# Cross-attention with routed low-rank adaptation, layer norm and graph layers

A Trainium2 kernel in raw Bass, and a series of changes to it. Each change is traced through the code, then its result is given.

Each engine walks its own step list (`PE_STEPS`, `ACT_STEPS`, `SP_STEPS` and others); a step word names a kind, where needed a batch and an index and, for the PE steps that open an output, its PSUM banks. The helper `after` turns a step's place among its kind into a semaphore count, and these counts order the engines against each other. For each of four batches the kernel computes attention over 64 context points, with the softmax shift carried in `q_stack` rows 96 to 99, then a layer norm, and then eight graph units that update `points`. Many products are formed from high and low parts, so one such sum is collected in PSUM by several matmuls without `start` after a first one with it. The last unit's `points` rows are stored by SP, which ends by waiting on `stored`.

## The inputs

The reference program's inputs, by name, type and shape:

~~~text
x: float32 [4, 256, 512]
ctx_4096: float32 [4, 64, 512]
fside_BxSxS_0: float32 [4, 256, 256]
mask_BxS2_ik0: int32 [4, 64]
L0_xattn_lora_B: float32 [8, 512, 64]
L0_xattn_router_W: float32 [8, 512]
L0_xattn_router_b: float32 [8]
L1_xattn_Wq: float32 [512, 512]
L1_xattn_bq: float32 [512]
L1_xattn_Wk: float32 [512, 512]
L1_xattn_bk: float32 [512]
L1_xattn_Wv: float32 [512, 512]
L1_xattn_bv: float32 [512]
L1_xattn_Wo: float32 [512, 512]
L1_xattn_bo: float32 [512]
L1_xattn_ln_g: float32 [512]
L1_xattn_ln_b: float32 [512]
~~~

## The kernel

This version passes the check below. Parts that the changes do not touch are left out, as marked.

~~~python
from contextlib import ExitStack
import concourse.bass as bass
from concourse import mybir
ALU = mybir.AluOpType
ACT = mybir.ActivationFunctionType
F32 = mybir.dt.float32
F32R = mybir.dt.float32r
BF16 = mybir.dt.bfloat16
I32 = mybir.dt.int32
U32 = mybir.dt.uint32
AX_X = mybir.AxisListType.X
P = 128
B, S, H = 4, 256, 512
V = 64
NH, HD = 32, 16
NE, R = 8, 64
KC = H // P
ST = S // P
HC = P // HD
NBLK, LAYERS = 4, 2
UNITS = NBLK * LAYERS
TOPK = 8
SLOPE = 0.01
LORA_SCALE = 32.0 / R
QK_SCALE = HD ** -0.5
MASKED = -1e30
TAKEN = -2.0 ** 127
TAKEN_SCALE = -2.0 ** -119
TAKEN_BIAS = -255.0
NAN_LIMIT = 1e4
LN_EPS = 1e-5
PART = 2 * HD
STACKED = 3 * PART + 4
BANKS = 8
BANK = 512
WARM_UP = 5
POOL_LN = ()
LOADS = "xyz0 ctxT x0 loraB wk xyz1 x1 small wq wv wo"
PE_STEPS = """
# ... lines 40 to 49 left out
gd0_1 at3_2 at3_3 wa1_1:1,6,1 wb1_1 wc1_1 adjT2:4,5 dist3_1:7 wd1_1 wa0_2:3,2,0 wb0_2 wc0_2 norm3:0,1 wd0_2 ga1_1:7,6
gb1_1 gc1_1 gd1_1 ga0_2:2,0 gb0_2 gc0_2 gd0_2 wa2_0:6,1,1 wa1_2:7,3,0 wb1_2 wb2_0 wc1_2 wd1_2 wc2_0 rows3:0,2 oa3 ob3
oc3 ga1_2:6,7 gb1_2 gc1_2 gd1_2 wd2_0 wa0_3:0,4,0 wb0_3 wc0_3 wd0_3 ga2_0:7,5 gb2_0 gc2_0 gd2_0 dist3_2:2 dist3_3:3
wa1_3:6,1,1 wb1_3 wc1_3 ga0_3:5,4 wd1_3 gb0_3 gc0_3 gd0_3 adjT3:2,3 wa3_0:1,7,0 wb3_0 wc3_0 ga1_3:2,5 gb1_3 wd3_0
gc1_3 gd1_3 ga3_0:3,4 gb3_0 gc3_0 wa0_4:0,6,0 gd3_0 wb0_4 wc0_4 wd0_4 wa2_1:3,4,1 wb2_1 wc2_1 wd2_1 ga0_4:7,5 gb0_4
wa3_1:1,3,0 gc0_4 gd0_4 ga2_1:6,2 gb2_1 gc2_1 gd2_1 wb3_1 wc3_1 wd3_1 wa1_4:0,4,1 wb1_4 wc1_4 ga3_1:3,1 gb3_1 wd1_4
gc3_1 gd3_1 wa2_2:5,2,0 wb2_2 wc2_2 wd2_2 ga1_4:1,3 gb1_4 gc1_4 gd1_4 wa3_2:7,6,1 wb3_2 wc3_2 wd3_2 ga2_2:4,0 gb2_2
gc2_2 gd2_2 ga3_2:7,2 gb3_2 gc3_2 gd3_2 wa1_5:4,6,1 wb1_5 wc1_5 wd1_5 wa2_3:0,2,0 wb2_3 wc2_3 ga1_5:3,6 wd2_3 gb1_5
gc1_5 gd1_5 ga2_3:1,0 gb2_3 gc2_3 wa3_3:4,2,1 wb3_3 wc3_3 wd3_3 gd2_3 wa1_6:7,1,0 wb1_6 wc1_6 wd1_6 ga3_3:5,6 gb3_3
gc3_3 gd3_3 wa2_4:0,2,1 wb2_4 wc2_4 wd2_4 ga1_6:1,4 gb1_6 wa3_4:7,5,0 wb3_4 ga2_4:2,3 gc1_6 gd1_6 wc3_4 wd3_4 gb2_4
gc2_4 gd2_4 ga3_4:4,6 gb3_4 gc3_4 gd3_4 wa0_5:0,3,1 wb0_5 wc0_5 wd0_5 wa2_5:2,4,0 wb2_5 wc2_5 ga0_5:1,7 wd2_5 gb0_5
gc0_5 gd0_5 wa3_5:3,5,1 wb3_5 wc3_5 wd3_5 ga2_5:0,7 gb2_5 gc2_5 gd2_5 wa0_6:5,4,0 wb0_6 wc0_6 wd0_6 ga3_5:6,2 gb3_5
gc3_5 gd3_5 wa2_6:3,1,1 wb2_6 wc2_6 wd2_6 ga0_6:2,0 gb0_6 gc0_6 gd0_6 wa3_6:6,4,0 wb3_6 wc3_6 wd3_6 ga2_6:7,5 gb2_6
gc2_6 gd2_6 ga3_6:1,0 wa0_7:3,4,0 wb0_7 wc0_7 wd0_7 gb3_6 gc3_6 gd3_6 wa2_7:5,7,1 wb2_7 wc2_7 wd2_7 ga0_7:2,0 gb0_7
gc0_7 ga2_7:3,4 gb2_7 gc2_7 gd2_7 wa3_7:5,6,1 wb3_7 wc3_7 wd3_7 wa1_7:2,3,0 wb1_7 wc1_7 wd1_7 ga3_7:1,5 gb3_7 gd0_7
gc3_7 gd3_7 ga1_7:3,7 gb1_7 gc1_7 gd1_7
"""
ACT_STEPS = """
sq0 low0 rE0 lbh wqh low1 mh0_0 rE1 mh0_1 kh kb0 sq1 woh mh1_0 adjC0 xh0_0 mh1_1 xh0_1 sq2 qh0_0 xb0_0 qf0_0 qh0_1
xb0_1 qf0_1 xh1_0 low2 adjC1 xh1_1 rE2 kb1 qh1_0 sh0 qf1_0 xb1_1 low3 mh2_0 mh2_1 vb0 qh1_1 qf1_1 rE3 xb1_0 ex0_0
ex0_1 ex0_2 ex0_3 xh2_0 xh2_1 kb2 ac0_0 ac0_1 qh2_0 sh1 ah0_0 qh2_1 ah0_1 xb2_0 qf2_0 mh3_1 qf2_1 xb2_1 mh3_0 vb1
ex1_0 dev0 ex1_1 kb3 sh2 ex1_2 xh3_0 ex1_3 xh3_1 fh ph0_0 ac1_1 ac1_0 vb2 qf3_0 qh3_0 ph0_1 qf3_1 ah1_0 qh3_1 xb3_0
uh0_0 uh0_1 ah1_1 ex2_0 ex2_1 dev1 sq3 ex2_2 ph1_1 ex2_3 sh3 ph1_0 xb3_1 ph0_3 ph0_2 ac2_1 ac2_0 uh1_1 ah2_0 vb3
uh0_2 ah2_1 uh1_0 uh0_3 ex3_0 dev2 ex3_1 ex3_2 ph1_3 ph1_2 ph0_4 ex3_3 ac3_0 ac3_1 ph0_5 uh1_2 uh1_3 uh0_4 ph2_0
ah3_0 uh0_5 ph2_1 ah3_1 ph1_4 ph1_5 uh1_5 ph0_6 uh1_4 uh2_0 adjC2 ph0_7 uh2_1 dev3 ph1_7 uh0_7 ph1_6 uh0_6 uh1_7
ph3_0 uh1_6 ph3_1 adjC3 uh3_0 ph2_2 ph0_9 uh3_1 ph0_8 ph2_3 uh0_8 ph3_2 uh0_9 uh2_2 ph1_8 ph3_3 uh2_3 ph1_9 uh3_3
uh3_2 ph2_4 uh1_9 uh1_8 ph2_5 uh2_5 ph3_5 ph3_4 ph1_10 uh2_4 uh3_4 uh3_5 ph1_11 ph2_6 ph0_10 ph2_7 ph0_11 uh1_11
uh1_10 uh2_7 uh2_6 ph3_7 ph3_6 ph1_12 ph1_13 uh3_6 ph2_8 uh3_7 uh1_12 uh1_13 ph2_9 ph3_8 uh2_8 ph3_9 uh2_9 uh3_8
uh3_9 ph2_11 ph2_10 ph1_15 uh0_10 uh0_11 ph3_10 ph3_11 uh2_10 uh2_11 ph0_12 ph0_13 uh3_10 uh3_11 ph2_13 uh0_12 uh0_13
ph2_12 uh2_13 ph3_13 uh2_12 ph3_12 ph0_15 uh3_12 ph0_14 uh3_13 ph2_15 ph2_14 ph1_14 uh0_14 uh0_15 uh2_14 ph3_15
uh2_15 ph3_14 uh3_14 uh3_15 uh1_15 uh1_14
"""
DVE_STEPS = """
# ... lines 83 to 102 left out
POOL_STEPS = """
# ... lines 104 to 109 left out
SP_STEPS = """
kst ld_xyz2 ks0 ld_x2 qsh0 qs0 ld_x3 sd0 qsh1 qs1 ks1 sd1 ld_fs qsh2 qs2 sd2 ks2 ld_xyz3 qsh3 sd3 ks3 qs3
"""
def steps_of(text):
    steps = []
    for word in text.split():
        name, _, where = word.partition(":")
        kind = name.rstrip("0123456789_")
        b, _, i = name[len(kind):].partition("_")
        steps.append((kind, int(b or 0), int(i or 0), tuple(int(k) for k in where.split(",") if k)))
    return steps
def xattn_graph_kernel(nc, xT, ctx, ctxT, mask, maskT, fsideT, lora_BT, router_WT, router_b,
# ... lines 122 to 146 left out
    with stack:
        def sb(name, shape, dt=F32, where=stack):
            return where.enter_context(nc.sbuf_tensor(name, shape, dt))
        def sem(name):
            return stack.enter_context(nc.semaphore(name))
        def under(*tensors):
            with ExitStack() as early:
                return [sb(name, shape, dt, early) for name, shape, dt in tensors]
# ... lines 155 to 220 left out
        def fb(name, shape, dt=F32):
            return sb(name, shape, dt, front)
# ... lines 223 to 256 left out
        psum = [stack.enter_context(nc.psum_tensor(f"slot{k}", [P, 2 * BANK], F32)) for k in range(BANKS // 2)]
# ... lines 258 to 301 left out
        near_ready = sem("near_ready")
        max_ready = sem("max_ready")
        shift_lo = sem("shift_lo")
        inv_ready = sem("inv_ready")
        att_ready = sem("att_ready")
        att_lo_ready = sem("att_lo_ready")
        var_ready = sem("var_ready")
        scale_ready = sem("scale_ready")
        centered = sem("centered")
        ln_dve = sem("ln_dve")
        fs_lo_ready = sem("fs_lo_ready")
        p_full_ready = sem("p_full_ready")
        u_lo_ready = sem("u_lo_ready")
        points_ready = sem("points_ready")
        sq_ready = sem("sq_ready")
        low_ready = sem("low_ready")
        lge_ready = sem("lge_ready")
        mixT_hi_ready = sem("mixT_hi_ready")
        x1_hi_ready = sem("x1_hi_ready")
        x_bo_ready = sem("x_bo_ready")
        q_ready = sem("q_ready")
        q_hi_ready = sem("q_hi_ready")
        k_hi_ready = sem("k_hi_ready")
        loraB_hi_ready = sem("loraB_hi_ready")
        wq_hi_ready = sem("wq_hi_ready")
        adj_copied = sem("adj_copied")
        shift_hi = sem("shift_hi")
        v_blk_ready = sem("v_blk_ready")
        prob_ready = sem("prob_ready")
        att_read = sem("att_read")
        att_hi_ready = sem("att_hi_ready")
# ... lines 333 to 345 left out
        wq_lo_ready = sem("wq_lo_ready")
        wo_lo_ready = sem("wo_lo_ready")
        k_blk_ready = sem("k_blk_ready")
        diag_ready = sem("diag_ready")
        half_ready = sem("half_ready")
        q_lo_ready = sem("q_lo_ready")
        adj_ready = sem("adj_ready")
        ln_pool = sem("ln_pool")
        p_lo_ready = sem("p_lo_ready")
        k_stored = sem("k_stored")
        k_stacked = sem("k_stacked")
        q_hi_stacked = sem("q_hi_stacked")
        q_lo_stacked = sem("q_lo_stacked")
        shift_stacked = sem("shift_stacked")
        stored = sem("stored")
        def after(eng, signal, kind, b=0, i=0, each=1):
            eng.wait_ge(signal, each * (nth[kind, b, i] + 1))
        def loaded(eng, name, count=1):
            eng.wait_ge(loads[name], 16 * count)
        def wait_ln(eng, b):
            if b in POOL_LN:
                after(eng, ln_pool, "pln", b)
            else:
                after(eng, ln_dve, "ln", b)
        def chain(eng, step):
            count = [0]
            def link(ins):
                count[0] += 1
                ins.then_inc(step, 1)
                eng.wait_ge(step, count[0])
            return link
        def flat(x, pattern="p c n -> p (c n)"):
            return x[:].rearrange(pattern)
        def half_of(x, i):
            return x[:, 2 * i:2 * i + 2].rearrange("p c n -> p (c n)")
        def unit(kind, n):
            return steps_by_kind[kind][n]
        def bank(kind, b, i=0, part=0):
            k = banks_of[kind, b, i][part]
            return psum[k // 2][:, (k % 2) * BANK:(k % 2 + 1) * BANK]
        def both_banks(kind, b, i=0):
            return psum[banks_of[kind, b, i][0] // 2]
        k_bounce = [nc.dram_tensor(f"k_{part}_bounce", (KC, P, B, V), F32, kind="Internal").ap()
                    for part in ("hi", "lo")]
        block = stack.enter_context(nc.Block())
        @block.sync
        def _(sp):
            def load(dst, src, name):
                sp.dma_start(dst, src).then_inc(loads[name], 16)
            def chunks(w):
                return w.rearrange("(c p) n -> p c n", p=P)
            def load_x(b):
                src = xT.rearrange("(c p) (b s) -> b p c s", p=P, b=B)[b]
                for c in range(0, KC, 2):
                    load(x_in[b % 2][:, c:c + 2], src[:, c:c + 2], f"x{b}_{c // 2}")
            def load_xyz(b):
                load(xyz[b][0:V, :], ctx[b], f"xyz{b}")
                load(xyz_n[b][0:V, :], ctx[b], f"xyz{b}")
# ... lines 404 to 430 left out
            for name in LOADS.split():
                load_first(name)
            def stack_queries(part, q, signal):
                for j in range(HC // 2):
                    sp.dma_start(q_stack[PART * part:PART * (part + 1), j::HC // 2, :].bitcast(F32),
                                 q[PART * j:PART * (j + 1)].bitcast(F32)).then_inc(signal, 16)
            for kind, b, i, _ in sp_steps:
                if kind == "ld_xyz":
                    after(sp, dist_done, "dist", 2 if b == 3 else 0, 3)
                    load_xyz(b)
                elif kind == "ld_x":
                    after(sp, x1_ready, "nan", b - 2, 0)
                    after(sp, x1_ready, "nan", b - 2, 1)
                    load_x(b)
                elif kind == "kst":
                    for n, (part, ready, count) in enumerate(((kT_hi, k_hi_ready, KC), (kT_lo, k_lo_ready, KC))):
                        sp.wait_ge(ready, count)
                        sp.dma_start(k_bounce[n].rearrange("c p b v -> p c (b v)"), part[:].bitcast(F32))\
                            .then_inc(k_stored, 16)
                elif kind == "ks":
                    if b == 0:
                        sp.wait_ge(k_stored, 32)
                        sp.wait_ge(k_stack_zero, 1)
                    else:
                        after(sp, weights_done, "w", b - 1, KC - 1)
                    for part, which in enumerate((0, 1, 0)):
                        for a in range(2):
                            row = PART * part + HD * a
                            src = k_bounce[which].rearrange("c (j a d) b v -> b a d (c j) v", a=2, d=HD)[b, a]
                            sp.dma_start(k_stack[row:row + HD, :, a, :].bitcast(F32), src).then_inc(k_stacked, 16)
                elif kind == "qsh":
                    after(sp, q_hi_ready, "qh", b, 0, each=2)
                    after(sp, q_hi_ready, "qh", b, 1, each=2)
                    if b >= 1:
                        after(sp, weights_done, "w", b - 1, KC - 1)
                    else:
                        sp.wait_ge(values_done, 1)
                        sp.wait_ge(keys_done, 1)
                    stack_queries(0, q_hi, q_hi_stacked)
                    stack_queries(1, q_hi, q_hi_stacked)
                elif kind == "qs":
                    after(sp, q_lo_ready, "ql", b, 0)
                    after(sp, q_lo_ready, "ql", b, 1)
                    stack_queries(2, q_lo, q_lo_stacked)
                elif kind == "sd":
                    after(sp, shift_hi, "sh", b)
                    after(sp, shift_lo, "sl", b)
                    if b >= 1:
                        after(sp, weights_done, "w", b - 1, KC - 1)
                    sp.dma_start(q_stack[3 * PART:STACKED].bitcast(F32), shiftT[:].bitcast(F32))\
                        .then_inc(shift_stacked, 16)
                elif kind == "ld_fs":
                    after(sp, update_done, "uc", B - 1)
                    load(fs_raw[:], fsideT.rearrange("k (c p) o -> p k c o", p=P), "fs")
            for b, i in steps_by_kind["pt"]:
                if i // 2 == UNITS - 1:
                    after(sp, points_ready, "pt", b, i)
                    sp.dma_start(out[b, P * (i % 2):P * (i % 2 + 1), :], points[:, b, i % 2]).then_inc(stored, 16)
            sp.wait_ge(stored, 2 * 16 * B)
        @block.tensor
        def _(pe):
            def mm(dst, lhsT, rhs, start, stop):
                return pe.matmul(dst, lhsT, rhs, start=start, stop=stop, skip_group_check=True)
            def split_products(ps, w_hi, w_lo, y_hi, y_lo, rows, cols):
                for c in cols:
                    for step, (w, y) in enumerate(((w_hi, y_hi), (w_lo, y_hi), (w_hi, y_lo))):
                        for k in rows:
                            last = mm(ps(c), w[:, k, c * P:(c + 1) * P], y[:, k, :], step == k == 0 and c % 2 == 0,
                                      step == 2 and k == KC - 1)
                return last
            def wait_read(kind, b, i, part):
                if kind == "lora":
                    after(pe, low_ready, "low", b)
                elif kind == "router":
                    after(pe, mix_ready, "rB", b, each=ST)
                elif kind == "mixed":
                    after(pe, mixT_lo_ready, "ml", b, part)
                elif kind == "ua":
                    after(pe, raw_ready, "raw", b, part)
                elif kind == "qa":
                    after(pe, q_ready, "qf", b, part, each=2)
                    after(pe, q_hi_ready, "qh", b, part, each=2)
                elif kind == "keys":
                    pe.wait_ge(k_lo_ready, KC)
# ... lines 515 to 544 left out
            def cols_of(kind, b, i=0):
                return lambda c: bank(kind, b, i, c // 2)[:, (c % 2) * S:(c % 2 + 1) * S]
# ... lines 547 to 550 left out
            for kind, b, i, _ in pe_steps:
# ... lines 552 to 563 left out
                elif kind == "mb":
                    pe.wait_ge(ones_ready, 1)
                    pe.wait_ge(mask_row_ready, 1)
                    mm(bank("mb", b)[:, 0:B * V], ones_row[:], mask_row[:], True, True).then_inc(mask_spread, 1)
                elif kind == "keys":
                    ps = both_banks("keys", b)
# ... lines 570 to 592 left out
                elif kind == "dist":
                    loaded(pe, f"xyz{b}", 2)
                    after(pe, sq_ready, "sq", b)
                    pe.wait_ge(dve_consts, 2)
                    mm(bank("dist", b, i), xyz[b][:, i * P:(i + 1) * P], xyz_n[b], True, True).then_inc(dist_done, 1)
                elif kind == "adjT":
                    pe.wait_ge(idents, 2)
# ... lines 600 to 640 left out
                elif kind == "rows":
                    after(pe, x_bo_ready, "xb", b, 0, each=2)
                    after(pe, x_bo_ready, "xb", b, 1, each=2)
                    for t in range(ST):
                        for k in range(KC):
                            pe.matmul(bank("rows", b, 0, t)[:, k * P:(k + 1) * P], x_bo[b][:, k, t * P:(t + 1) * P],
                                      ident[:], start=k == 0, stop=False, is_transpose=True, skip_group_check=True)
                elif kind == "sc":
                    ps = both_banks("sc", b, i)
                    after(pe, q_hi_ready, "qh", b, i % 2, each=2)
                    after(pe, k_blk_ready, "kb", b, each=2 * KC)
                    t = i // 2
                    for j in range(2):
                        c = 2 * (i % 2) + j
                        last = mm(ps[:, j * H:(j + 1) * H], q_hi[:, c, t * P:(t + 1) * P],
                                  k_blk_hi[:, c].rearrange("p h v -> p (h v)"), True, True)
                    last.then_inc(scores_done, 1)
                elif kind == "shift":
                    ps = bank("shift", b)
                    for n in range(4):
                        after(pe, max_ready, "mx", b, n)
                    for t in range(ST):
                        last = pe.transpose(ps[0:NH, t * P:(t + 1) * P], shift[:, t, :], ident[:])
                    last.then_inc(shift_done, 1)
                elif kind == "w":
                    ps = both_banks("w", b, i)
                    after(pe, k_stacked, "ks", b, each=6 * 16)
                    after(pe, q_hi_stacked, "qsh", b, each=2 * (HC // 2) * 16)
                    after(pe, q_lo_stacked, "qs", b, each=(HC // 2) * 16)
                    after(pe, shift_stacked, "sd", b, each=16)
                    for j in range(4):
                        pair = 4 * ((j + i) % KC) + j
                        last = mm(ps[:, j * S:(j + 1) * S],
                                  k_stack[0:STACKED, pair].rearrange("p h v -> p (h v)"), q_stack[0:STACKED, pair, :],
                                  True, True)
                    last.then_inc(weights_done, 1)
                elif kind == "at":
                    pe.wait_ge(blk_consts, 2)
                    after(pe, v_blk_ready, "vb", b, each=2)
                    after(pe, prob_ready, "ex", b, i)
                    ps, sums = both_banks("at", b), bank("at", b, 0, 2)
                    for j in range(4):
                        c = (j + i) % KC
                        mm(ps[PART * j:PART * (j + 1), c * S:(c + 1) * S], v_blk[:, 4 * c + j, :],
                           probT[:, i % 2, j * S:(j + 1) * S], True, True)
                    for j in range(4):
                        c = (j + i) % KC
                        last = mm(sums[PART * c:PART * (c + 1), 0:S], sum_cols[:, j, :],
                                  probT[:, i % 2, j * S:(j + 1) * S], i == 0, i == KC - 1)
                    last.then_inc(attend_done, 1)
                elif kind == "norm":
# ... lines 692 to 694 left out
                    for c in (0, 2, 1, 3):
                        rows = slice(2 * PART * (c // 2), 2 * PART * (c // 2 + 1))
                        last = mm(ps[:, c * S:(c + 1) * S], row_of[rows, c % 2, :], inv_sums[rows, :], True, True)
                    last.then_inc(norm_done, 1)
                elif kind in ("oa", "ob", "oc"):
# ... lines 700 to 702 left out
                    for t in {"oa": (0, 1), "ob": (0,), "oc": (1,)}[kind]:
                        for k in (0, 1) if kind == "oa" else (2, 3):
                            for step, (aa, ww) in enumerate(((att_hi, wo_hi), (att_hi, wo_lo), (att_lo, wo_hi))):
                                last = mm(bank("rows", b, 0, t), aa[:, k, t * P:(t + 1) * P], ww[:, k, :],
                                          False, step == 2 and k == KC - 1)
                    if kind == "ob":
                        last.then_inc(half_output, 1)
                    elif kind == "oc":
                        last.then_inc(output_done, 1)
                elif kind == "wa":
                    after(pe, p_hi_ready, "ph", b, 2 * i)
                    pe.wait_ge(fs_lo_ready, 1)
                    cols = cols_of("wa", b, i)
                    for m in range(KC):
                        for ww in (fs_hi, fs_lo):
                            mm(cols(m), p_hi[b][:, m * P:(m + 1) * P], ww[:, i % NBLK, 0, :],
                               ww is fs_hi and m % 2 == 0, False)
                elif kind == "wb":
                    after(pe, p_lo_ready, "pl", b, 2 * i)
                    after(pe, p_hi_ready, "ph", b, 2 * i + 1)
                    cols = cols_of("wa", b, i)
                    for m in range(KC):
                        mm(cols(m), p_lo[b][:, m * P:(m + 1) * P], fs_hi[:, i % NBLK, 0, :], False, False)
                    for m in range(KC):
                        for ww in (fs_hi, fs_lo):
                            mm(cols(m), p_hi[b][:, H + m * P:H + (m + 1) * P], ww[:, i % NBLK, 1, :], False, False)
                elif kind in ("wc", "wd"):
                    after(pe, p_lo_ready, "pl", b, 2 * i + 1)
                    cols = cols_of("wa", b, i)
                    for m in (0, 1) if kind == "wc" else (2, 3):
                        last = mm(cols(m), p_lo[b][:, H + m * P:H + (m + 1) * P], fs_hi[:, i % NBLK, 1, :], False, True)
                    last.then_inc(wp_half if kind == "wc" else wp_done, 1)
                elif kind in ("ga", "gb"):
                    if kind == "ga":
                        after(pe, adj_ready, "diag", b)
                    after(pe, u_hi_ready, "uh", b, 2 * i + (kind == "gb"))
                    for o in range(ST):
                        for m in (0, 1) if kind == "ga" else (2, 3):
                            mm(bank("ga", b, i, o), u_hi[:, u_buf[b, i], m, o * P:(o + 1) * P], adj[:, b, m, :],
                               m == 0, False)
                elif kind in ("gc", "gd"):
                    o = 0 if kind == "gc" else 1
                    after(pe, u_lo_ready, "ul", b, 2 * i)
                    after(pe, u_lo_ready, "ul", b, 2 * i + 1)
                    for m in range(KC):
                        last = mm(bank("ga", b, i, o), u_lo[:, u_buf[b, i], m, o * P:(o + 1) * P],
                                  adj[:, b, m, :], False, m == KC - 1)
                    last.then_inc(spread_half if kind == "gc" else spread_done, 1)
        @block.scalar
        def _(act):
            act.dma_start(mask_row_i[:], mask.rearrange("b v -> (b v)").unsqueeze(0)).then_inc(loads["mask_all"], 16)
            act.dma_start(a_router[:, :, R:R + NE], router_WT.rearrange("(c p) n -> p c n", p=P))\
               .then_inc(loads["routerW"], 16)
            act.dma_start(rb_all[:], router_b.unsqueeze(0).broadcast_to([P, NE])).then_inc(loads["rb"], 16)
            for kind, b, i, _ in act_steps:
                if kind == "sq":
                    loaded(act, f"xyz{b}", 2)
                    act.activation(xyz_n[b][V:P, :], xyz_n[b][0:V, :], ACT.Square).then_inc(sq_ready, 1)
                elif kind == "lbh":
                    loaded(act, "loraB")
# ... lines 763 to 818 left out
                elif kind == "qh":
# ... lines 820 to 822 left out
                    else:
                        after(act, scores_done, "sc", b - 1, i)
                        after(act, scores_done, "sc", b - 1, i + 2)
                        after(act, q_hi_stacked, "qsh", b - 1, each=2 * (HC // 2) * 16)
                        after(act, q_lo_ready, "ql", b - 1, i)
                    after(act, query_done if i else query_half, "qc" if i else "qb", b)
# ... lines 829 to 839 left out
                elif kind == "kb":
                    if b >= 1:
                        after(act, scores_done, "sc", b - 1, 3)
                    else:
                        act.wait_ge(k_blk_zero, 1)
                        act.wait_ge(half_ready, 1)
                    act.wait_ge(k_hi_ready, KC)
                    for j in range(KC):
                        rows = slice(PART * j, PART * (j + 1))
                        for a in range(2):
                            act.activation(k_blk_hi[rows, :, 2 * j + a, :],
                                           kT_hi[rows, :, b * V:(b + 1) * V].bitcast(F32), ACT.Copy,
                                           scale=half_col[rows, a:a + 1]).then_inc(k_blk_ready, 1)
                elif kind == "sh":
                    if b >= 1:
                        after(act, shift_stacked, "sd", b - 1, each=16)
                    after(act, shift_done, "shift", b)
                    act.activation(shiftT[0:NH, :], bank("shift", b)[0:NH, 0:S], ACT.Copy)\
                       .then_inc(shift_hi, 1)
                elif kind == "vb":
                    if b == 0:
                        act.wait_ge(blk_consts, 1)
                        act.wait_ge(v_ready, 1)
                    else:
                        after(act, attend_done, "at", b - 1, KC - 1)
                    rows = (b % 2) * V
                    src = v_rows[rows:rows + V, b // 2].rearrange("p (j i d) -> p j i d", i=2, d=HD)
                    for half in range(2):
                        act.activation(v_blk[half * V:(half + 1) * V, :, HD * half:HD * (half + 1)],
                                       src[:, :, half], ACT.Copy).then_inc(v_blk_ready, 1)
                elif kind == "ex":
# ... lines 871 to 927 left out
        def _(pool):
# ... lines 929 to 952 left out
            pool.wait_ge(idents, 2)
            def low_part(lo, full, hi, parts, ready):
                n = lo.shape[1] // parts
                for k in range(parts):
                    cut = slice(k * n, (k + 1) * n)
                    pool.tensor_tensor(lo[:, cut], full[:, cut], hi[:, cut].bitcast(F32), ALU.subtract)\
                        .then_inc(ready, 1)
            for kind, b, i, _ in pool_steps:
                if kind == "zk":
# ... lines 962 to 1019 left out
        def _(dve):
# ... lines 1021 to 1025 left out
            for kind, b, i, _ in dve_steps:
# ... lines 1027 to 1084 left out
                elif kind in ("rA", "rB"):
# ... lines 1086 to 1093 left out
                    else:
# ... lines 1095 to 1097 left out
                        for t in range(ST):
                            dve.scalar_tensor_tensor(mix[:, t], tiles[:, t, 0:R].unsqueeze(1).broadcast_to([P, NE, R]),
                                                     inv[:, t:t + 1],
                                                     lge[:, t].unsqueeze(2).broadcast_to([P, NE, R]),
                                                     ALU.mult, ALU.mult).then_inc(mix_ready, 1)
                elif kind == "ml":
                    after(dve, mixT_hi_ready, "mh", b, i)
# ... lines 1105 to 1137 left out
                elif kind == "sl":
                    after(dve, shift_hi, "sh", b)
                    dve.tensor_tensor(shiftT[NH:2 * NH, :], bank("shift", b)[0:NH, 0:S],
                                      shiftT[0:NH, :].bitcast(F32), ALU.subtract).then_inc(shift_lo, 1)
                elif kind == "rc":
                    after(dve, attend_done, "at", b, KC - 1)
# ... lines 1144 to 1150 left out
                elif kind == "dv":
                    after(dve, att_read, "ac", b, i)
                    after(dve, norm_done, "norm", b)
                    dve.tensor_tensor(half_of(attT, i), half_of(attT, i), both_banks("norm", b)[:, i * BANK:(i + 1) * BANK],
                                      ALU.mult).then_inc(att_ready, 1)
                elif kind == "al":
                    after(dve, att_hi_ready, "ah", b, i)
# ... lines 1158 to 1163 left out
                elif kind == "rd":
# ... lines 1165 to 1168 left out
                    dve.scalar_tensor_tensor(to_norm[:, b], mean_var[:, b, :, 0], -1.0, rstd[:, b],
                                             ALU.mult, ALU.mult).then_inc(scale_ready, 1)
                elif kind == "ce":
                    loaded(dve, "ln", 2)
                    after(dve, var_ready, "st", b, i)
                    dve.scalar_tensor_tensor(points[:, b, i], bank("rows", b, 0, i), mean_var[:, b, i, 0:1], g_all[:],
                                             ALU.subtract, ALU.mult).then_inc(centered, 1)
                elif kind == "ln":
                    after(dve, dev_ready, "dev", b)
# ... lines 1178 to 1180 left out
                    for t in range(ST):
                        last = dve.scalar_tensor_tensor(points[:, b, t], points[:, b, t], rstd[:, b, t:t + 1],
                                                        b_all[:], ALU.mult, ALU.add)
                    last.then_inc(ln_dve, 1)
                elif kind == "fl":
# ... lines 1186 to 1188 left out
                elif kind == "lk":
# ... lines 1190 to 1193 left out
                        after(dve, x1_ready, "nan", B - 1, 1)
                    if i < 2:
                        wait_ln(dve, b)
                    else:
                        after(dve, points_ready, "pt", b, i - 2)
                    pts = points[:, b, i % 2]
                    dve.scalar_tensor_tensor(p_full[:, p_buf[b, i]], pts, SLOPE, pts, ALU.mult, ALU.max)\
                       .then_inc(p_full_ready, 1)
                elif kind == "ul":
                    u = u_buf[b, i // 2]
                    after(dve, u_hi_ready, "uh", b, i)
                    dve.tensor_tensor(half_of(u_lo[:, u], i % 2), bank("wa", b, i // 2, i % 2),
                                      half_of(u_hi[:, u], i % 2).bitcast(F32), ALU.subtract).then_inc(u_lo_ready, 1)
                elif kind == "pt":
                    pts = points[:, b, i % 2]
                    after(dve, spread_done if i % 2 else spread_half, "gd" if i % 2 else "gc", b, i // 2)
                    dve.scalar_tensor_tensor(pts, bank("ga", b, i // 2, i % 2), 1.0 / (TOPK + 1), pts,
                                             ALU.mult, ALU.add).then_inc(points_ready, 1)
def kernel(**inputs):
    import numpy as np
    import concourse.bacc as bacc
    from concourse.bass_utils import run_bass_kernel_spmd
    a = {k: np.asarray(v) for k, v in inputs.items()}
    ctx = a["ctx_4096"]
    arrays = {
        "xT": a["x"].reshape(B * S, H).T,
        "ctx": ctx,
        "ctxT": ctx.reshape(B * V, H).T,
        "mask": a["mask_BxS2_ik0"],
        "maskT": a["mask_BxS2_ik0"].T,
        "fsideT": a["fside_BxSxS_0"].transpose(0, 2, 1),
# ... lines 1225 to 1233 left out
    arrays = {k: np.ascontiguousarray(v) for k, v in arrays.items()}
    nc = bacc.Bacc("TRN2", target_bir_lowering=False, num_devices=1)
    args = [nc.dram_tensor(f"in_{k}", v.shape, mybir.dt.from_np(v.dtype), kind="ExternalInput").ap()
            for k, v in arrays.items()]
    out = nc.dram_tensor("out_points", (B, S, H), F32, kind="ExternalOutput").ap()
    xattn_graph_kernel(nc, *args, out)
    r = run_bass_kernel_spmd(nc, [{f"in_{k}": v for k, v in arrays.items()}], core_ids=[0])
    return r.results[0]["out_points"]
~~~

## The check

Each version is built for the chip and then run in the instruction-level simulator with its race detector on. The run must end, and the outputs must be finite and agree with the reference within bounds. A version can fail by a data race (a PSUM bank conflict among them), a semaphore race, a deadlock, NaN or inf, wrong values, a read of memory that it has not written, or a refusal by the build. The simulator fills memory that was never written with NaN and refuses most reads of bytes that still belong to an earlier tile.

## Change 1, to the kernel above

This one passes the check and is taken as given; a later change starts from it.

~~~diff
--- before.py
+++ after.py
@@ -358,6 +358,10 @@
         q_lo_stacked = sem("q_lo_stacked")
         shift_stacked = sem("shift_stacked")
         stored = sem("stored")
+        tail = steps_by_kind["pt"][-1]
+        tail_cols = (slice(0, H // 2), slice(H // 2, H))
+        def tail_half(part):
+            return bank("ga", tail[0], UNITS - 1, 1 + part)[:, 0:H // 2]
         def after(eng, signal, kind, b=0, i=0, each=1):
             eng.wait_ge(signal, each * (nth[kind, b, i] + 1))
         def loaded(eng, name, count=1):
~~~

## Change 2, to the kernel above

~~~diff
--- before.py
+++ after.py
@@ -314,6 +314,8 @@
         u_lo_ready = sem("u_lo_ready")
         points_ready = sem("points_ready")
         sq_ready = sem("sq_ready")
+        tail_spread = sem("tail_spread")
+        tail_ready = sem("tail_ready")
         low_ready = sem("low_ready")
         lge_ready = sem("lge_ready")
         mixT_hi_ready = sem("mixT_hi_ready")
@@ -358,6 +360,8 @@
         q_lo_stacked = sem("q_lo_stacked")
         shift_stacked = sem("shift_stacked")
         stored = sem("stored")
+        tail = steps_by_kind["pt"][-1]
+        tail_cols = (slice(0, H // 2), slice(H // 2, H))
         def after(eng, signal, kind, b=0, i=0, each=1):
             eng.wait_ge(signal, each * (nth[kind, b, i] + 1))
         def loaded(eng, name, count=1):
@@ -483,10 +487,15 @@
                     after(sp, update_done, "uc", B - 1)
                     load(fs_raw[:], fsideT.rearrange("k (c p) o -> p k c o", p=P), "fs")
             for b, i in steps_by_kind["pt"]:
-                if i // 2 == UNITS - 1:
+                if (b, i) == tail:
+                    for part, cols in enumerate(tail_cols):
+                        sp.wait_ge(tail_ready, part + 1)
+                        sp.dma_start(out[b, P * (i % 2):P * (i % 2 + 1), cols], points[:, b, i % 2, cols])\
+                          .then_inc(stored, 16)
+                elif i // 2 == UNITS - 1:
                     after(sp, points_ready, "pt", b, i)
                     sp.dma_start(out[b, P * (i % 2):P * (i % 2 + 1), :], points[:, b, i % 2]).then_inc(stored, 16)
-            sp.wait_ge(stored, 2 * 16 * B)
+            sp.wait_ge(stored, 2 * 16 * B + 16)
         @block.tensor
         def _(pe):
             def mm(dst, lhsT, rhs, start, stop):
@@ -744,6 +753,13 @@
                     o = 0 if kind == "gc" else 1
                     after(pe, u_lo_ready, "ul", b, 2 * i)
                     after(pe, u_lo_ready, "ul", b, 2 * i + 1)
+                    if (b, 2 * i + o) == tail:
+                        for cols in tail_cols:
+                            for m in range(KC):
+                                last = mm(bank("ga", b, i, o)[:, cols], u_lo[:, u_buf[b, i], m, o * P:(o + 1) * P],
+                                          adj[:, b, m, cols], False, m == KC - 1)
+                            last.then_inc(tail_spread, 1)
+                        continue
                     for m in range(KC):
                         last = mm(bank("ga", b, i, o), u_lo[:, u_buf[b, i], m, o * P:(o + 1) * P],
                                   adj[:, b, m, :], False, m == KC - 1)
@@ -1206,6 +1222,13 @@
                                       half_of(u_hi[:, u], i % 2).bitcast(F32), ALU.subtract).then_inc(u_lo_ready, 1)
                 elif kind == "pt":
                     pts = points[:, b, i % 2]
+                    if (b, i) == tail:
+                        for part, cols in enumerate(tail_cols):
+                            dve.wait_ge(tail_spread, part + 1)
+                            dve.scalar_tensor_tensor(pts[:, cols], bank("ga", b, i // 2, i % 2)[:, cols],
+                                                     1.0 / (TOPK + 1), pts[:, cols], ALU.mult, ALU.add)\
+                               .then_inc(tail_ready, 1)
+                        continue
                     after(dve, spread_done if i % 2 else spread_half, "gd" if i % 2 else "gc", b, i // 2)
                     dve.scalar_tensor_tensor(pts, bank("ga", b, i // 2, i % 2), 1.0 / (TOPK + 1), pts,
                                              ALU.mult, ALU.add).then_inc(points_ready, 1)
~~~

The last `pt` step's low-part matmuls, vector update and store are split into two column halves, paced by the new semaphores `tail_spread` and `tail_ready`. Two things are to be checked: whether the DVE read of the first half is kept apart from the PE writes of the second half in the same PSUM bank, and whether every remaining wait on `spread_done`, `points_ready` and `stored` is reached.

`ga1_7:3,7` is the last spread step, so its second output, finished by `gd1_7`, lies in bank 7: `psum[3]`, columns 512 to 1023. In the tail branch the PE adds four low-part matmuls into columns 0:256 of that bank, the fourth with `last.then_inc(tail_spread, 1)`, and goes straight on to four matmuls into columns 256:512. The DVE passes `dve.wait_ge(tail_spread, part + 1)` at count 1 and reads columns 0:256. Count 1 covers the first four matmuls and none of the next four, and the PE loop has no wait between the halves.

The Trainium skill's PSUM page forbids two engines in one bank and quadrant at once, even at disjoint columns. Both use partitions 0 to 127, so the DVE read races with the PE writes in bank 7.

The counts do close. The other 31 `gd` steps supply what their `pt` steps ask of `spread_done`. `lk` asks `points_ready` for no `pt` index above 13. `stored` receives 7 · 16 + 2 · 16 = 144, equal to `2 * 16 * B + 16`.

Verdict: it fails with a data race.

Result: the version failed with a data race.

~~~text
PsumBankConflict: PSUM bank conflict (core 0): DVE READ(slot3) and the earlier PE WRITE(slot3) both use PSUM bank 7, partitions 0-31, and nothing orders them: the earlier instruction is PE instruction #2210 and engine DVE is only synchronized with PE instructions through #2206. Two engines may not access one 2048-byte PSUM bank within the same 32-partition quadrant at the same time, reads included and whether or not their bytes overlap (here partitions 0-127 on PE and 0-127 on DVE): the bank is one single-ported RAM per partition and the hardware does not arbitrate. On trn2 the NEFF runs to completion and NRT reports TRAINIUM_NC_ERROR_TYPE_PSUM_COLLISION (NRT_EXEC_COMPLETED_WITH_ERR, code 1004), a colliding read can return corrupted data and a colliding Activation or DVE write is mostly dropped; measured for every pairing of a PE write, an Activation read or write and a DVE read or write in one block, clean across quadrants and across banks. Order the two with a semaphore wait, or put them on different banks. (neuron-cc's scheduler fences such pairs, in a pass concourse does not run; Tile serializes the accesses to each PSUM bank.)
[cut]
~~~

## Change 3, to the kernel above

~~~diff
--- before.py
+++ after.py
@@ -473,12 +473,12 @@
                     after(sp, q_lo_ready, "ql", b, 1)
                     stack_queries(2, q_lo, q_lo_stacked)
                 elif kind == "sd":
-                    after(sp, shift_hi, "sh", b)
-                    after(sp, shift_lo, "sl", b)
                     if b >= 1:
                         after(sp, weights_done, "w", b - 1, KC - 1)
-                    sp.dma_start(q_stack[3 * PART:STACKED].bitcast(F32), shiftT[:].bitcast(F32))\
-                        .then_inc(shift_stacked, 16)
+                    for part, ready, step in ((0, shift_hi, "sh"), (1, shift_lo, "sl")):
+                        after(sp, ready, step, b)
+                        sp.dma_start(q_stack[3 * PART + 2 * part:3 * PART + 2 * part + 2].bitcast(F32),
+                                     shiftT[NH * part:NH * (part + 1), :].bitcast(F32)).then_inc(shift_stacked, 16)
                 elif kind == "ld_fs":
                     after(sp, update_done, "uc", B - 1)
                     load(fs_raw[:], fsideT.rearrange("k (c p) o -> p k c o", p=P), "fs")
@@ -852,7 +852,7 @@
                                            scale=half_col[rows, a:a + 1]).then_inc(k_blk_ready, 1)
                 elif kind == "sh":
                     if b >= 1:
-                        after(act, shift_stacked, "sd", b - 1, each=16)
+                        after(act, shift_stacked, "sd", b - 1, each=32)
                     after(act, shift_done, "shift", b)
                     act.activation(shiftT[0:NH, :], bank("shift", b)[0:NH, 0:S], ACT.Copy)\
                        .then_inc(shift_hi, 1)
~~~

The copy of `shiftT` into `q_stack` becomes two copies, one per half, each adding 16 to `shift_stacked`, and the ACT wait in `sh` now counts 32 per batch. Two things are to be checked: whether the ACT wait in `sh` covers both reads of `shiftT`, and whether the PE wait before the `w` matmuls covers both writes of `q_stack`.

ACT's `sh` for batch b ≥ 1 waits for 32 · b. Each batch's two copies add 16 + 16, and batch b's own copies start only behind its `shift_hi`, which `sh` raises. So 32 · b needs both copies of every earlier batch, and both reads of `shiftT` are over before ACT rewrites it. That place holds.

The PE still has `after(pe, shift_stacked, "sd", b, each=16)`, which for batch 0 asks for 16. SP issues the copy into `q_stack` rows 96:98 after `shift_hi` and the copy into rows 98:100 after `shift_lo`, without waiting for the first to complete, so both can be in flight. The Trainium skill's DMA page says that completion is not first in, first out, and that increments of two copies sharing a semaphore can fill each other's count.

A value of 16 therefore does not say which copy has landed. The `w` matmuls of batch 0 read `q_stack[0:STACKED, pair, :]`, all 100 rows, while one pair of rows may be missing. Either copy can meet the wait: a semaphore race on `shift_stacked`.

Verdict: it fails with a semaphore race.

Result: the version failed with a semaphore race.

~~~text
SemaphoreRace: PE (I-733) waits for semaphore $225 shift_stacked >= 16, which can be met by SP (I-116) (incremented it to 16) and also by SP (I-118) (incremented it to 32): on hardware the wait may pass after either.
~~~

## Change 4, on top of change 1

This one passes the check and is taken as given; some later changes start from it.

~~~diff
--- before.py
+++ after.py
@@ -62,7 +62,7 @@
 gc3_5 gd3_5 wa2_6:3,1,1 wb2_6 wc2_6 wd2_6 ga0_6:2,0 gb0_6 gc0_6 gd0_6 wa3_6:6,4,0 wb3_6 wc3_6 wd3_6 ga2_6:7,5 gb2_6
 gc2_6 gd2_6 ga3_6:1,0 wa0_7:3,4,0 wb0_7 wc0_7 wd0_7 gb3_6 gc3_6 gd3_6 wa2_7:5,7,1 wb2_7 wc2_7 wd2_7 ga0_7:2,0 gb0_7
 gc0_7 ga2_7:3,4 gb2_7 gc2_7 gd2_7 wa3_7:5,6,1 wb3_7 wc3_7 wd3_7 wa1_7:2,3,0 wb1_7 wc1_7 wd1_7 ga3_7:1,5 gb3_7 gd0_7
-gc3_7 gd3_7 ga1_7:3,7 gb1_7 gc1_7 gd1_7
+gc3_7 gd3_7 ga1_7:3,7,4 gb1_7 gc1_7 gd1_7
 """
 ACT_STEPS = """
 sq0 low0 rE0 lbh wqh low1 mh0_0 rE1 mh0_1 kh kb0 sq1 woh mh1_0 adjC0 xh0_0 mh1_1 xh0_1 sq2 qh0_0 xb0_0 qf0_0 qh0_1
@@ -314,6 +314,8 @@
         u_lo_ready = sem("u_lo_ready")
         points_ready = sem("points_ready")
         sq_ready = sem("sq_ready")
+        tail_spread = sem("tail_spread")
+        tail_ready = sem("tail_ready")
         low_ready = sem("low_ready")
         lge_ready = sem("lge_ready")
         mixT_hi_ready = sem("mixT_hi_ready")
@@ -487,10 +489,15 @@
                     after(sp, update_done, "uc", B - 1)
                     load(fs_raw[:], fsideT.rearrange("k (c p) o -> p k c o", p=P), "fs")
             for b, i in steps_by_kind["pt"]:
-                if i // 2 == UNITS - 1:
+                if (b, i) == tail:
+                    for part, cols in enumerate(tail_cols):
+                        sp.wait_ge(tail_ready, part + 1)
+                        sp.dma_start(out[b, P * (i % 2):P * (i % 2 + 1), cols], points[:, b, i % 2, cols])\
+                          .then_inc(stored, 16)
+                elif i // 2 == UNITS - 1:
                     after(sp, points_ready, "pt", b, i)
                     sp.dma_start(out[b, P * (i % 2):P * (i % 2 + 1), :], points[:, b, i % 2]).then_inc(stored, 16)
-            sp.wait_ge(stored, 2 * 16 * B)
+            sp.wait_ge(stored, 2 * 16 * B + 16)
         @block.tensor
         def _(pe):
             def mm(dst, lhsT, rhs, start, stop):
@@ -742,12 +749,24 @@
                     after(pe, u_hi_ready, "uh", b, 2 * i + (kind == "gb"))
                     for o in range(ST):
                         for m in (0, 1) if kind == "ga" else (2, 3):
+                            if (b, 2 * i + o) == tail:
+                                for part, cols in enumerate(tail_cols):
+                                    mm(tail_half(part), u_hi[:, u_buf[b, i], m, o * P:(o + 1) * P], adj[:, b, m, cols],
+                                       m == 0, False)
+                                continue
                             mm(bank("ga", b, i, o), u_hi[:, u_buf[b, i], m, o * P:(o + 1) * P], adj[:, b, m, :],
                                m == 0, False)
                 elif kind in ("gc", "gd"):
                     o = 0 if kind == "gc" else 1
                     after(pe, u_lo_ready, "ul", b, 2 * i)
                     after(pe, u_lo_ready, "ul", b, 2 * i + 1)
+                    if (b, 2 * i + o) == tail:
+                        for part, cols in enumerate(tail_cols):
+                            for m in range(KC):
+                                last = mm(tail_half(part), u_lo[:, u_buf[b, i], m, o * P:(o + 1) * P],
+                                          adj[:, b, m, cols], False, m == KC - 1)
+                            last.then_inc(tail_spread, 1)
+                        continue
                     for m in range(KC):
                         last = mm(bank("ga", b, i, o), u_lo[:, u_buf[b, i], m, o * P:(o + 1) * P],
                                   adj[:, b, m, :], False, m == KC - 1)
@@ -1210,6 +1229,13 @@
                                       half_of(u_hi[:, u], i % 2).bitcast(F32), ALU.subtract).then_inc(u_lo_ready, 1)
                 elif kind == "pt":
                     pts = points[:, b, i % 2]
+                    if (b, i) == tail:
+                        for part, cols in enumerate(tail_cols):
+                            dve.wait_ge(tail_spread, part + 1)
+                            dve.scalar_tensor_tensor(pts[:, cols], tail_half(part),
+                                                     1.0 / (TOPK + 1), pts[:, cols], ALU.mult, ALU.add)\
+                               .then_inc(tail_ready, 1)
+                        continue
                     after(dve, spread_done if i % 2 else spread_half, "gd" if i % 2 else "gc", b, i // 2)
                     dve.scalar_tensor_tensor(pts, bank("ga", b, i // 2, i % 2), 1.0 / (TOPK + 1), pts,
                                              ALU.mult, ALU.add).then_inc(points_ready, 1)
~~~

## Change 5, to the kernel above

~~~diff
--- before.py
+++ after.py
@@ -473,12 +473,12 @@
                     after(sp, q_lo_ready, "ql", b, 1)
                     stack_queries(2, q_lo, q_lo_stacked)
                 elif kind == "sd":
-                    after(sp, shift_hi, "sh", b)
-                    after(sp, shift_lo, "sl", b)
                     if b >= 1:
                         after(sp, weights_done, "w", b - 1, KC - 1)
-                    sp.dma_start(q_stack[3 * PART:STACKED].bitcast(F32), shiftT[:].bitcast(F32))\
-                        .then_inc(shift_stacked, 16)
+                    for part, ready, step in ((0, shift_hi, "sh"), (1, shift_lo, "sl")):
+                        after(sp, ready, step, b)
+                        sp.dma_start(q_stack[3 * PART + 2 * part:3 * PART + 2 * part + 2].bitcast(F32),
+                                     shiftT[NH * part:NH * (part + 1), :].bitcast(F32)).then_inc(shift_stacked, 16)
                 elif kind == "ld_fs":
                     after(sp, update_done, "uc", B - 1)
                     load(fs_raw[:], fsideT.rearrange("k (c p) o -> p k c o", p=P), "fs")
@@ -667,7 +667,7 @@
                     after(pe, k_stacked, "ks", b, each=6 * 16)
                     after(pe, q_hi_stacked, "qsh", b, each=2 * (HC // 2) * 16)
                     after(pe, q_lo_stacked, "qs", b, each=(HC // 2) * 16)
-                    after(pe, shift_stacked, "sd", b, each=16)
+                    after(pe, shift_stacked, "sd", b, each=32)
                     for j in range(4):
                         pair = 4 * ((j + i) % KC) + j
                         last = mm(ps[:, j * S:(j + 1) * S],
@@ -852,7 +852,7 @@
                                            scale=half_col[rows, a:a + 1]).then_inc(k_blk_ready, 1)
                 elif kind == "sh":
                     if b >= 1:
-                        after(act, shift_stacked, "sd", b - 1, each=16)
+                        after(act, shift_stacked, "sd", b - 1, each=32)
                     after(act, shift_done, "shift", b)
                     act.activation(shiftT[0:NH, :], bank("shift", b)[0:NH, 0:S], ACT.Copy)\
                        .then_inc(shift_hi, 1)
~~~

The copy of `shiftT` into `q_stack` becomes two copies, one per half, and the waits on `shift_stacked` in the PE and ACT streams count 32 per batch. Two things are to be checked: whether the two copies together fill the same `q_stack` rows with the same values as the single copy, and whether every wait on `shift_stacked` requires both copies of its batch to have landed.

`shiftT` has 2 · 32 = 64 rows: ACT's `sh` writes 0:32 and DVE's `sl` writes 32:64. A `q_stack` row holds 16 pairs of 256 columns, so the single copy put row r at `q_stack` row 96 + r // 16, pair r % 16. Part 0 now takes rows 0:32 to 96:98 after `shift_hi`, and part 1 takes rows 32:64 to 98:100 after `shift_lo`: the same mapping. While part 0 is in flight `sl` writes only rows 32:64, which part 0 does not read. Both copies still follow `weights_done` of the previous batch.

Each batch adds 2 · 16 = 32. The PE asks for 32 · (b + 1) before `w`, and batch b + 1's copies are held behind `weights_done` of batch b, so that count needs both copies of batch b. ACT's `sh` asks for 32 · b, and batch b's copies start behind the `shift_hi` that `sh` raises, so both earlier reads of `shiftT` are over. `sl` follows `sh` through `shift_hi`, which protects rows 32:64 as well.

Verdict: it passes the check.

Result: the version passed the check.

## Change 6, on top of change 4

~~~diff
--- before.py
+++ after.py
@@ -749,11 +749,6 @@
                     after(pe, u_hi_ready, "uh", b, 2 * i + (kind == "gb"))
                     for o in range(ST):
                         for m in (0, 1) if kind == "ga" else (2, 3):
-                            if (b, 2 * i + o) == tail:
-                                for part, cols in enumerate(tail_cols):
-                                    mm(tail_half(part), u_hi[:, u_buf[b, i], m, o * P:(o + 1) * P], adj[:, b, m, cols],
-                                       m == 0, False)
-                                continue
                             mm(bank("ga", b, i, o), u_hi[:, u_buf[b, i], m, o * P:(o + 1) * P], adj[:, b, m, :],
                                m == 0, False)
                 elif kind in ("gc", "gd"):
~~~

The branch that sent the tail's high-part matmuls in `ga` and `gb` to `tail_half` is removed, so they write `bank("ga", b, i, o)` at full width. Two things are to be checked: whether each half's high and low products accumulate in the bank that the DVE reads, and whether each bank that `tail_half` names gets a matmul with `start` set before the low-part matmuls add to it.

With `ga1_7:3,7,4`, `bank("ga", b, i, o)` for the tail's o = 1 is bank 7. `ga` and `gb` now put the high products of all 512 columns there, with `start` at m = 0. In `gd` the low products of columns 0:256 go to `tail_half(0)`, bank 7, columns 0:256, on top of their high products, so the first half is whole. The low products of columns 256:512 go to `tail_half(1)`, bank 4, columns 0:256. Their high products stay in bank 7, columns 256:512, while the DVE reads part 1 from bank 4.

Bank 4 gets no matmul with `start` in this unit: the four in `gd` pass `False`. Its previous holder is `ga2_7:3,4`, whose second output set the written-bits on all 512 columns. The Trainium skill's PSUM page states that a matmul without the first flag adds where the bit is set, and that only TensorE instructions change the bits, so the DVE's read of that sum left them set.

So part 1 is batch 2's old sum plus batch 1's low products, without batch 1's high products. Batch 1's `points`, rows 128 to 255, columns 256 to 511, come out with wrong values.

Verdict: it gives wrong values.

Result: the version gave wrong values.

~~~text
output 0 (4, 256, 512): relative error 3.950e-02 (under 2e-2 is asked for); farthest at (1, 240, 300): 0.7278104424476624 for -1.1681642532348633
~~~

## Change 7, on top of change 4

~~~diff
--- before.py
+++ after.py
@@ -761,9 +761,9 @@
                     after(pe, u_lo_ready, "ul", b, 2 * i)
                     after(pe, u_lo_ready, "ul", b, 2 * i + 1)
                     if (b, 2 * i + o) == tail:
-                        for part, cols in enumerate(tail_cols):
+                        for cols in tail_cols:
                             for m in range(KC):
-                                last = mm(tail_half(part), u_lo[:, u_buf[b, i], m, o * P:(o + 1) * P],
+                                last = mm(bank("ga", b, i, o)[:, cols], u_lo[:, u_buf[b, i], m, o * P:(o + 1) * P],
                                           adj[:, b, m, cols], False, m == KC - 1)
                             last.then_inc(tail_spread, 1)
                         continue
~~~

The tail's low-part matmuls in `gd` now write column slices of `bank("ga", b, i, o)` instead of `tail_half(part)`, while the high-part matmuls and the DVE read keep `tail_half`. Two things are to be checked: whether both halves that the DVE reads hold high and low products, and whether the DVE read of `tail_half(0)` is kept apart from PE writes to its bank.

The high products follow `tail_half`: output columns 0:256 are in bank 7, columns 0:256, and output columns 256:512 are in bank 4, columns 0:256. The low products now go to `bank("ga", b, i, o)[:, cols]`, which is bank 7 for both halves. The first half is complete. The second half's low products land in bank 7, columns 256:512, while the DVE takes that half from bank 4, so its sum lacks them.

The fourth low-part matmul of the first half raises `tail_spread` to 1. The PE loop then issues four more matmuls into bank 7, columns 256:512, with no wait on the DVE. At count 1 the DVE reads `tail_half(0)`, bank 7, columns 0:256. Its wait covers the matmuls up to the first increment and none of the next four.

Both accesses use partitions 0 to 127 of one PSUM bank, where disjoint columns give no protection: the read and the writes collide, a data race. It is met before the missing low products, because it strikes at the DVE's first tail read, ahead of the second half's update and of any comparison of outputs.

Verdict: it fails with a data race.

Result: the version failed with a data race.

~~~text
PsumBankConflict: PSUM bank conflict (core 0): DVE READ(slot3) and the earlier PE WRITE(slot3) both use PSUM bank 7, partitions 0-31, and nothing orders them: the earlier instruction is PE instruction #2214 and engine DVE is only synchronized with PE instructions through #2210. Two engines may not access one 2048-byte PSUM bank within the same 32-partition quadrant at the same time, reads included and whether or not their bytes overlap (here partitions 0-127 on PE and 0-127 on DVE): the bank is one single-ported RAM per partition and the hardware does not arbitrate. On trn2 the NEFF runs to completion and NRT reports TRAINIUM_NC_ERROR_TYPE_PSUM_COLLISION (NRT_EXEC_COMPLETED_WITH_ERR, code 1004), a colliding read can return corrupted data and a colliding Activation or DVE write is mostly dropped; measured for every pairing of a PE write, an Activation read or write and a DVE read or write in one block, clean across quadrants and across banks. Order the two with a semaphore wait, or put them on different banks. (neuron-cc's scheduler fences such pairs, in a pass concourse does not run; Tile serializes the accesses to each PSUM bank.)
[cut]
~~~
